# A change to a kernel

A Trainium2 kernel in raw Bass. Each change is traced through the code before it is run; then its result is given, and at the end why.

## The inputs

From the reference program:

~~~python
kernel_name = 'mk_lm_tower_d1_tok_ids768_r4_78b94b'
~~~

The reference program's inputs, by name, type and shape:

~~~text
x: int32 [16, 128]
mask_BS_i1_0: int32 [16, 128]
L0_tok_word_emb: float32 [50257, 192]
L0_tok_pos_emb: float32 [512, 192]
L0_tok_type_emb: float32 [2, 192]
L0_tok_ln_gamma: float32 [192]
L0_tok_ln_beta: float32 [192]
L0_attn_w_qkv: float32 [576, 192]
L0_attn_w_proj: float32 [192, 192]
L0_attn_b_proj: float32 [192]
L0_ffn_Wsc: float32 [192, 4]
L0_ffn_bsc: float32 [4]
L0_ffn_W1c: float32 [4, 192, 768]
L0_ffn_b1c: float32 [4, 768]
L0_ffn_W2c: float32 [4, 768, 192]
L0_ffn_b2c: float32 [4, 192]
L0_ffn_Wsu: float32 [192, 4]
L0_ffn_bsu: float32 [4]
L0_ffn_W1u: float32 [4, 192, 768]
L0_ffn_b1u: float32 [4, 768]
L0_ffn_W2u: float32 [4, 768, 192]
L0_ffn_b2u: float32 [4, 192]
~~~

## The kernel

This version passes the check below. Parts that the changes do not touch are left out, as marked.

~~~python
from contextlib import ExitStack
import concourse.bass as bass
from concourse import mybir
F32 = mybir.dt.float32
F16 = mybir.dt.float16
BF16 = mybir.dt.bfloat16
I32 = mybir.dt.int32
ALU = mybir.AluOpType
ACT = mybir.ActivationFunctionType
AX = mybir.AxisListType.X
ds = bass.ds
P = 128
SEQS = 16
NT = SEQS
# ... lines 15 to 17 left out
DX = 2 * P
HEADS = 12
HD = D // HEADS
RG = 4
CH = HEADS // RG
QC = CH * P
# ... lines 24 to 26 left out
E = 4
CAP = N // E
LAG = 6
# ... lines 30 to 32 left out
EPS = 1e-5
# ... lines 34 to 47 left out
def upto(engine, semaphore, count):
    if not isinstance(count, int) or count > 0:
        engine.wait_ge(semaphore, count)
def clip(count, most):
    return min(count, most) if isinstance(count, int) else count
def within(i, n):
    return not isinstance(i, int) or 0 <= i < n
def build(nc, ids, types, word, pos, type_emb, gamma, beta, wqkvp, b_proj,
          wr, wexp, b1, b2, xrows, out):
    with ExitStack() as ctx:
        def sb(name, shape, dt):
            return ctx.enter_context(nc.sbuf_tensor(name, shape, dt))
# ... lines 60 to 62 left out
        before = sb("before", [P, P], F16)
# ... lines 64 to 67 left out
        minus_half = sb("minus_half", [P, 3], F32)
# ... lines 69 to 82 left out
        wr_sb = sb("wr_sb", [P, 2, 2 * E], F32)
# ... lines 84 to 90 left out
        stage = sb("stage", [P, 4096], F32)
        w1_f = sb("w1_f", [P, 2, 2 * F], F32)
        e_w = sb("e_w", [P, 2 * E, W1], F16)
        e_2 = sb("e_2", [P, 2 * E, W2], F32)
        masked = sb("masked", [P, F], F16)
        w1 = sb("w1", [P, 2, W1], F16)
        h = sb("h", [P, NT, D], F32)
        row_xs = sb("row_xs", [P, P], F16)
        bias_h = sb("bias_h", [P, 2, D], F16)
# ... lines 100 to 106 stand in the diff
        t_hi = sb("t_hi", [P, 2 * DX], F16)
        t_lo = sb("t_lo", [P, 2 * DX], F16)
        warm = sb("warm", [1, 1], F32)
        q_sb = sb("q_sb", [P, 2, QW], F32)
        k_sb = sb("k_sb", [P, 2, QC], F32)
        v_sb = sb("v_sb", [P, 2, HEADS, 2 * HD], F32)
        o_t = sb("o_t", [P, QC], F32)
        negmax = sb("negmax", [P, RG, CH], F32)
        probs = sb("probs", [P, RG, CH, P], F32)
        probs_t = sb("probs_t", [P, RG, CH, P], F32)
        rden = sb("rden", [P, HEADS, 1], F32)
        h2 = sb("h2", [P, 2, D], F32)
        xg = sb("xg", [P, GB, DX], F32)
        xg_hi = sb("xg_hi", [P, 2, DX], F16)
        xg_lo = sb("xg_lo", [P, 2, DX], F16)
        yb = sb("yb", [P, D], F32)
        y = sb("y", [P, YB, D], F32)
        xn2 = sb("xn2", [P, 2, DX], F32)
        x2t = sb("x2t", [P, 2, P], F32)
        logits = sb("logits", [P, NT, 2 * E], F32)
# ... lines 127 to 138 left out
        first = sb("first", [P, R2], F32)
# ... lines 140 to 159 left out
        slot_lo = sb("slot_lo", [P, NT], I32)
        slot_lf = sb("slot_lf", [P, NT], F32)
        valid = sb("valid", [P, NT], F32)
        tokv = sb("tokv", [P, NT], F32)
        scv = sb("scv", [P, NT], F32)
        scale_c = scale[:, :].rearrange("p (i r) -> p i r", r=2)[:, :, 0]
        e_2h = e_2[:, :, :].bitcast(F16)
        h_all = h[:, :, :].rearrange("p t d -> p (t d)")
        w2_f = [probs[:, :, :, :].rearrange("p r c k -> p (r c k)")[:, 0:W2],
# ... lines 169 to 174 stand in the diff
        oh_s = st[:, 0:N // 2].bitcast(F16).rearrange("p (t s) -> p t s", t=NT)
        at0 = N // 2 + 3 * F
        oh_t = st[:, at0:at0 + NT * TC].rearrange("p (i t) -> p i t", i=NT)
        oh_m = st[:, at0 + NT * TC:at0 + 2 * NT * TC].bitcast(F16).rearrange("p (i a t) -> p i a t", i=NT, a=2)
        inv = sb("inv", [P, 2, TC], F32)
        empty = sb("empty", [P, TC], F32)
        out_f = sb("out_f", [P, TC], F32)
        experts = sb("experts", [1, TT], I32)
        idx_in = sb("idx_in", [P, TT], I32)
# ... lines 184 to 186 left out
        bank = ctx.enter_context(nc.psum_tensor("bank", [P, 8, 512], F32))
        V_BANK, X2_BANK, T_BANK, Q_BANK = 4, 5, 6, 7
# ... lines 189 to 203 left out
        s_mv = [sem(f"s_mv{n}") for n in range(3)]
        s_ve, s_rs = sem("s_ve"), sem("s_rs")
        s_hg, s_h, s_bias, s_xn = sem("s_hg"), sem("s_h"), sem("s_bias"), sem("s_xn")
        s_T, s_Thi, s_Tlo = sem("s_T"), sem("s_Thi"), sem("s_Tlo")
        s_Q, s_K, s_VY, s_R = sem("s_Q"), sem("s_K"), sem("s_VY"), sem("s_R")
        s_q, s_k = sem("s_q"), sem("s_k")
# ... lines 210 to 213 left out
        s_PT = [sem(f"s_PT{r}") for r in range(RG)]
        s_PTe = [sem(f"s_PTe{r}") for r in range(RG)]
        s_OT, s_OB = sem("s_OT"), sem("s_OB")
        s_O, s_rd, s_att = sem("s_O"), sem("s_rd"), sem("s_att")
        s_xn2 = sem("s_xn2")
        s_X2, s_x2t, s_lg = sem("s_X2"), sem("s_x2t"), sem("s_lg")
# ... lines 220 to 233 left out
        wide = lambda t: t.rearrange("p t d -> p (t d)")
# ... lines 235 to 239 left out
        def lookup(engine, found, first, n):
            got = nc.values_load_multi_w_load_instructions(
                experts[0:1, ds(first, n)], engines=[engine], min_val=0, max_val=2 * E - 1,
                skip_runtime_bounds_check_because="a count of E - 1 comparisons, plus 0 or E")[1]
            for m in range(n):
                found[first + m] = got[m]
        block = ctx.enter_context(nc.Block())
        @block.sync
        def _(sp):
            sp.dma_start(ids_sb[:, :], ids).then_inc(s_ids, 16)
            sp.dma_start(pos_sb[:, :], pos).then_inc(s_emb, 16)
            sp.dma_start(wide(ty[:, :, :]), type_emb.broadcast_to([P, 2 * D])).then_inc(s_emb, 16)
# ... lines 252 to 258 left out
            sp.dma_start(wr_sb[:, :, :], wr).then_inc(s_biases, 16)
# ... lines 260 to 268 left out
            def body(i):
# ... lines 270 to 274 left out
                if within(n, NT):
                    sp.wait_ge(s_h2, n + 1)
                    upto(sp, s_out0, 16 * n)
                    sp.dma_start(out[ds(n * P, P), :], h2[:, n % 2, :]).then_inc(s_out0, 16)
                if i == NT + 3:
                    for r in range(RG):
                        sp.wait_ge(s_PT[r], NT)
                    sp.wait_ge(s_O, NT)
# ... lines 283 to 286 left out
                if within(n, NT):
                    sp.wait_ge(s_xn2, n + 1)
                    upto(sp, s_x, 32 * n)
                    sp.dma_start(xrows[ds(n * P, P), 0:D], xn2[:, n % 2, 0:D]).then_inc(s_x, 16)
                    sp.dma_start(xrows[ds(n * P, P), D:DX], xn2[:, n % 2, P:D]).then_inc(s_x, 16)
            each_step(body)
            sp.dma_start(wide(b2_sb[:, :, :]), b2.broadcast_to([P, 2 * E * D])).then_inc(s_b2, 16)
# ... lines 294 to 296 left out
        def _(pool):
            pool.memset(minus_half[:, :], -0.5).then_inc(s_const, 1)
# ... lines 299 to 306 left out
            pool.wait_ge(s_const, 3)
            pool.memset(low_rows[P // 2:P, :], XS).then_inc(s_const, 1)
            pool.wait_ge(s_const, 4)
            pool.iota(low_heads_i[:, :], pattern=[[0, 1]], base=0, channel_multiplier=1).then_inc(s_const, 1)
            def word_rows(n):
                pool.indirect_dma_start(
                    out=h[:, n, :], out_offset=None, in_=word,
                    in_offset=bass.IndirectOffsetOnAxis(ap=ids_sb[:, n:n + 1], axis=0)).then_inc(s_word[n % 4], 16)
            def embedding(n):
# ... lines 316 to 328 stand in the diff
                at = (n + 1) % 2
                for lo, to in ((0, 0), (P, D)):
                    pool.tensor_scalar(xn[:, n % 2, to:to + D - lo], h[:, n, lo:], mv[:, at, 1, 0:1], rstd[:, at, 1:2],
                                       ALU.subtract, ALU.mult).then_inc(s_xn, 1)
            def second_norm(n):
                if n == NT - 1:
                    return
                pool.wait_ge(s_rs, n + LAG + 1)
                upto(pool, s_X2, n - 1)
                upto(pool, s_x, 32 * (n - 1))
                at = (n + LAG) % 2
                pool.tensor_scalar(xn2[:, n % 2, 0:D], h2[:, n % 2, :], mv[:, at, 2, 0:1], rstd[:, at, 2:3],
                                   ALU.subtract, ALU.mult).then_inc(s_xn2, 1)
# ... lines 342 to 349 left out
            roots(0)
            embedding(2)
            roots(1)
            word_rows(3)
            roots(2)
            first_norm(1)
            embedding(3)
            word_rows(4)
            word_rows(5)
            embedding(4)
            for table, pattern, base, each in ((iota_s, [[1, P]], 0, 0), (iota_t, [[1, TC]], 0, 0),
                                               (token1, [[P, NT]], 1, 1), (iota_m, [[1, STEPS]], 1, 0),
                                               (ranked, [[-1, E]], E, 0), (iota_r, [[P, NT]], 0, 0)):
# ... lines 363 to 380 stand in the diff
                               scale_c.unsqueeze(2).broadcast_to([P, NT, TC]), ALU.mult).then_inc(s_pperm, 1)
            pool.wait_ge(s_x, 32 * NT)
            pool.wait_ge(s_out0, 16 * NT)
            def gather(g):
                if g in (0, TC):
                    pool.wait_ge(s_route, 1 + (g == TC))
                upto(pool, s_XT, g - GB + 1)
                pool.indirect_dma_start(
                    out=xg[:, g % GB, :], out_offset=None, in_=xrows,
                    in_offset=bass.IndirectOffsetOnAxis(ap=idx_in[:, g:g + 1], axis=0)).then_inc(s_gather[g % GB], 16)
            def scatter(o):
# ... lines 392 to 397 left out
                pool.indirect_dma_start(
                    out=out, out_offset=bass.IndirectOffsetOnAxis(ap=idx_out[:, o:o + 1], axis=0),
                    in_=y[:, o % YB, :], in_offset=None, bounds_check=N - 1, oob_is_err=False,
                    compute_op=ALU.add).then_inc(s_scatter[o % YB], 16)
# ... lines 402 to 411 left out
        def _(act_e):
# ... lines 413 to 427 left out
            def queries(n):
                if within(n, NT):
                    act_e.wait_ge(s_Q, n + 1)
                    act_e.activation(q_sb[:, n % 2, :], bank[:, Q_BANK, 0:QW], ACT.Copy,
                                     scale=UN * SCORE).then_inc(s_q, 1)
            def exps(n, r):
                if within(n, NT):
                    act_e.wait_ge(s_max[r], n + 1)
                    upto(act_e, s_PT[r], n)
                    for c in range(CH):
                        ins = act_e.activation(probs[:, r, c, :], bank[:, r, c * P:(c + 1) * P], ACT.Exp,
# ... lines 439 to 445 stand in the diff
                                     bank[:, r, 0:QC], ACT.Copy).then_inc(s_PTe[r], 1)
            def rows_hi(n):
# ... lines 448 to 453 stand in the diff
                if within(n, NT):
# ... lines 455 to 463 stand in the diff
                    act_e.wait_ge(s_O, n + 1)
                    upto(act_e, s_OB, n)
                    act_e.activation(o_t[:, :], bank[:, Q_BANK, 0:QC], ACT.Copy).then_inc(s_OT, 1)
            def halves_hi(i):
# ... lines 468 to 486 stand in the diff
            act_e.activation(warm[:, :], ident[0:1, 0:1], ACT.Gelu).then_inc(s_warm, 1)
            act_e.wait_ge(s_warm, 2)
            for x in range(E):
                act_e.wait_ge(s_second[x], 16)
                act_e.activation(e_2h[:, E + x, 0:W2], w2_f[x], ACT.Copy, scale=XS).then_inc(s_2hi, 1)
            def expert_hi(t):
                act_e.wait_ge(s_XT, t + 1)
                upto(act_e, s_H[1], t - 1)
                act_e.activation(xg_hi[:, t % 2, :], bank[:, 4, 0:DX], ACT.Copy,
# ... lines 496 to 500 left out
            for t in range(TT):
# ... lines 502 to 510 left out
                for half in range(2):
                    act_e.wait_ge(s_H[half], t + 1)
                    for f in range(half * 3, half * 3 + 3):
                        ins = act_e.activation(
                            act[:, par, f * P:(f + 1) * P],
                            bank[:, 2 * par + half, (f % 3) * P:(f % 3 + 1) * P],
                            ACT.Gelu, bias=b1_sb[:, ds(found[t], 1), f:f + 1].rearrange("p a b -> p (a b)"),
# ... lines 518 to 523 left out
        def _(dve):
# ... lines 525 to 531 left out
            dve.tensor_scalar(masks[:, 0:1], low_heads_i[:, :], -UN / HD, UN, ALU.mult, ALU.add).then_inc(s_dconst, 1)
            dve.wait_ge(s_dconst, 2)
            for c in range(2):
                rows = slice(c * (P // 2), (c + 1) * (P // 2))
                dve.tensor_copy(masks[rows, 2:3], masks[rows, c:c + 1]).then_inc(s_dconst, 1)
            dve.wait_ge(s_dconst, 4)
            dve.memset(mv[:, :, :, :].rearrange("p a m c -> p (a m c)"), 1.0).then_inc(s_zero, 1)
            for n in range(2):
                dve.memset(xn2[:, n, D:DX], 1.0).then_inc(s_zero, 1)
            dve.wait_ge(s_emb, 16 * 3)
            dve.tensor_tensor(pos_sb[:, :], pos_sb[:, :], ty[:, 0, :], ALU.add).then_inc(s_pt, 1)
# ... lines 543 to 564 left out
            def projection_bias_2():
                dve.wait_ge(s_bias, 6)
                stt(out=bias_m[:, 1, :], in0=bias_h[:, 1, :], scalar=ident[:, 1:2], in1=bias_m[:, 0, :], op0=ALU.mult,
                    op1=ALU.add).then_inc(s_bias, 1)
                dve.tensor_tensor(bias_f[:, 1, :], bias_f[:, 1, :], bias_h[:, 1, :], ALU.subtract).then_inc(s_bias, 1)
                dve.wait_ge(s_bias, 8)
                stt(out=bias_rows[:, :], in0=bias_f[:, 1, :], scalar=ident[:, 2:3], in1=bias_m[:, 1, :], op0=ALU.mult,
                    op1=ALU.add).then_inc(s_bias, 1)
# ... lines 573 to 577 left out
                dve.wait_ge(s_whi, 2)
                stt(out=w_mix[:, a:b], in0=st[:, AC + a:AC + b], scalar=XS, in1=w_tmp[:, a:b], op0=ALU.mult,
                    op1=ALU.subtract).then_inc(s_wsplit, 1)
            def bn_stats(m, source, ready, n):
                if within(n, NT):
                    dve.wait_ge(ready, n + 1)
                    dve.bn_stats(out=stats[:, m, :], in_=source).then_inc(s_st[m], 1)
            def bn_aggr(m, n, at, used, count):
                if within(n, NT):
# ... lines 587 to 592 stand in the diff
                high = masked[:, :] if n % 2 else e_w[:, x, 0:F]
                stt(out=e_w[:, x, F + n % 2 * F:2 * F + n % 2 * F], in0=w1_f[:, x % 2, n % 2 * F:(n % 2 + 1) * F],
                    scalar=XS, in1=high, op0=ALU.mult, op1=ALU.subtract).then_inc(s_esplit, 1)
            def maxima(n, r):
                if within(n, NT):
                    dve.wait_ge(s_S[r // 2], n + 1)
                    upto(dve, s_P[r], n)
                    dve.tensor_reduce(negmax[:, r, :], bank[:, r, 0:QC].rearrange("p (c k) -> p c k", c=CH),
                                      AX, ALU.max, negate=True).then_inc(s_max[r], 1)
            def type_rows(n):
                if within(n, NT):
                    dve.wait_ge(s_add, n + 1)
                    stt(out=h[:, n, :], in0=ty[:, 1, :], scalar=types_f[:, n:n + 1], in1=h[:, n, :], op0=ALU.mult,
                        op1=ALU.add).then_inc(s_e, 1)
            def scaled(n):
                if within(n, NT):
                    if n == 0:
                        dve.wait_ge(s_small, 16 * 2)
                    dve.wait_ge(s_mv[0], n + 1)
                    stt(out=h[:, n, :], in0=h[:, n, :], scalar=mv[:, n % 2, 0, 0:1], in1=gamma_sb[:, :],
                        op0=ALU.subtract, op1=ALU.mult).then_inc(s_hg, 1)
            def embedded(n):
                if within(n, NT):
                    dve.wait_ge(s_rs, n + 1)
                    dve.wait_ge(s_hg, n + 1)
                    stt(out=h[:, n, :], in0=h[:, n, :], scalar=rstd[:, n % 2, 0:1], in1=beta_sb[:, :],
                        op0=ALU.mult, op1=ALU.add).then_inc(s_h, 1)
            def rows_lo(n):
                if within(n, NT + 3):
                    dve.wait_ge(s_Thi, n + 1)
                    lo, hi = (0 if within(n, NT) else DX), (2 * DX if within(n - 3, NT) else DX)
                    stt(out=t_lo[:, lo:hi], in0=bank[:, T_BANK, lo:hi], scalar=XS, in1=t_hi[:, lo:hi],
                        op0=ALU.mult, op1=ALU.subtract).then_inc(s_Tlo, 1)
            def keys_out(n):
                if within(n, NT):
                    dve.wait_ge(s_K, n + 1)
                    upto(dve, s_S[RG - 1], n - 1)
                    dve.tensor_tensor(k_sb[:, n % 2, 0:QW].rearrange("p (c k) -> p c k", c=2),
                                      bank[:, T_BANK, 0:P].unsqueeze(1).broadcast_to([P, 2, P]),
                                      masks[:, 0:2].unsqueeze(2).broadcast_to([P, 2, P]), ALU.mult).then_inc(s_k, 1)
                    dve.tensor_scalar(k_sb[:, n % 2, QW:], bank[:, T_BANK, P:QW], masks[:, 2:3], None,
                                      ALU.mult).then_inc(s_k, 1)
            def values_out(n):
                if within(n, NT):
                    dve.wait_ge(s_VY, n + 1)
                    upto(dve, s_O, n - 1)
                    dve.tensor_scalar(v_sb[:, n % 2, :, 0:HD],
                                      bank[:, V_BANK, 0:D].rearrange("p (h e) -> p h e", h=HEADS),
                                      UN * VS, None, ALU.mult).then_inc(s_v, 1)
            def normalised(n):
                if within(n, NT):
                    dve.wait_ge(s_OB, n + 1)
                    o = bank[:, X2_BANK, 0:QC].rearrange("p (h e) -> p h e", h=HEADS)
                    dve.reciprocal(rden[:, :, :], o[:, :, HD:HD + 1]).then_inc(s_rd, 1)
                    dve.wait_ge(s_rd, n + 1)
                    upto(dve, s_T, n + 3)
                    for h0, at in ((0, 0), (P // HD, D)):
                        g = HEADS - h0
                        dve.tensor_tensor(att[:, at:at + g * HD].rearrange("p (h e) -> p h e", h=g),
                                          o[:, h0:HEADS, 0:HD], rden[:, h0:HEADS, :].broadcast_to([P, g, HD]),
                                          ALU.mult).then_inc(s_att, 1)
            def residual(n):
                if within(n, NT):
                    dve.wait_ge(s_VY, n + 4)
                    upto(dve, s_out0, 16 * (n - 1))
                    upto(dve, s_xn2, n - 1)
                    stt(out=h2[:, n % 2, :], in0=bank[:, V_BANK, D:2 * D], scalar=UN / VS,
                        in1=h[:, n, :], op0=ALU.mult, op1=ALU.add).then_inc(s_h2, 1)
            def logits_out(n):
                if within(n, NT):
                    if n < NT - 3:
# ... lines 664 to 671 stand in the diff
            def maxima(n, r):
                if within(n, NT):
                    dve.wait_ge(s_S[r], n + 1)
# ... lines 675 to 680 stand in the diff
                bn_stats(1, h[:, n % NT, :], s_h, n)
            def last_second_norm():
                n = NT - 1
                at = (n + LAG) % 2
                dve.wait_ge(s_rs, n + LAG + 1)
                dve.wait_ge(s_X2, n - 1)
                dve.wait_ge(s_x, 32 * (n - 1))
                dve.wait_ge(s_xn2, n)
                dve.tensor_scalar(xn2[:, n % 2, 0:D], h2[:, n % 2, :], mv[:, at, 2, 0:1], rstd[:, at, 2:3],
                                  ALU.subtract, ALU.mult).then_inc(s_xn2, 1)
            def stats_of_h2(n):
                bn_stats(2, h2[:, n % 2, :], s_h2, n)
            def first_rows():
                dve.wait_ge(s_rs, 2)
                for lo, to in ((0, 0), (P, D)):
# ... lines 696 to 731 stand in the diff
                if i in (-1, 0, 1):
                    projection_bias(i + 1)
            each_step(body)
            count = [1]
            def own(*written):
                for ins in written:
                    ins.then_inc(s_r, 1)
                count[0] += len(written)
                dve.wait_ge(s_r, count[0])
            by_router = logits[:, :, :].rearrange("p i (r e) -> p (i r) e", r=2)
# ... lines 742 to 747 left out
            first_c = first[:, :].rearrange("p (i r) -> p i r", r=2)[:, :, 0]
# ... lines 749 to 752 left out
            dve.wait_ge(s_lg, NT)
# ... lines 754 to 758 left out
            own(dve.tensor_reduce(first[:, :], chosen[:, :, :], AX, ALU.max))
            dve.tensor_tensor(ohx[:, 0:NT, :], chosen_c, spread(first_c, NT), ALU.is_equal).then_inc(s_ohx, 1)
            own(dve.tensor_tensor(oh[:, :, :], chosen[:, :, :], spread(first[:, :], R2), ALU.is_equal))
            dve.wait_ge(s_ex, 1)
            own(dve.tensor_reduce(den[:, :], ex[:, :, :], AX, ALU.add),
# ... lines 764 to 772 left out
            def route_in():
# ... lines 774 to 777 left out
                own(dve.tensor_tensor(late[:, 2, :, :], late[:, 0, :, :], late[:, 1, :, :], ALU.add))
                own(dve.tensor_reduce(dropped[:, :], late[:, 2, :, :], AX, ALU.add))
                dve.tensor_tensor(ohx[:, 0:NT, :], oh_r[:, :, 1, :], spread(dropped[:, :], NT),
                                  ALU.mult).then_inc(s_ohx, 1)
            def route_kept():
                dve.wait_ge(s_ohx, 2)
                own(dve.tensor_reduce(valid[:, :], ohx[:, 0:NT, :], AX, ALU.add))
# ... lines 785 to 787 left out
            def route_ranks(u):
# ... lines 789 to 792 left out
                with nc.allow_low_precision(reason="sums of one whole number and zeros"):
                    own(dve.tensor_reduce(ends[:, 0, E:], held[:, :, :], AX, ALU.add),
                        dve.tensor_reduce(slot_i[:, 0, :], pos3[:, :, :], AX, ALU.add))
                own(dve.tensor_tensor(ends[:, 1, E:], ends[:, 0, E:], ends[:, 0, E - 1:2 * E - 1], ALU.add),
                    dve.tensor_scalar(slot_lo[:, :], slot_i[:, 0, :], P - 1, None, ALU.bitwise_and))
            def route_tiles(u):
                own(dve.tensor_tensor(ends[:, 2, E:], ends[:, 1, E:], ends[:, 1, E - 2:2 * E - 2], ALU.add),
                    dve.tensor_copy(slot_lf[:, :], slot_lo[:, :]))
                own(stt(out=pos2[:, :, :], in0=in_order(ends[:, 2, E - 1:2 * E - 1], NT),
                        scalar=float(P), in1=pre, op0=ALU.mult, op1=ALU.add))
                own(dve.tensor_tensor(pos3[:, :, :], pos2[:, :, :], ohx[:, 0:NT, :], ALU.mult))
                with nc.allow_low_precision(reason="sums of one whole number and zeros"):
                    own(dve.tensor_reduce(slot_i[:, 1, :], pos3[:, :, :], AX, ALU.add))
                own(dve.tensor_scalar(slot_hi[:, :], slot_i[:, 1, :], 7, None, ALU.logical_shift_right))
            def route_experts(u):
# ... lines 808 to 810 left out
                own(dve.tensor_reduce(tile_e[:, 0:n_t], ge[:, 0:n_t, :], AX, ALU.add))
                own(dve.tensor_scalar(experts[0:1, t0:t0 + n_t], tile_e[0:1, 0:n_t], float(E * u), None, ALU.add))
# ... lines 813 to 827 left out
            def route_out(u):
                n_t, t0 = (TC, 0) if u == 0 else (TU, TC)
                dve.wait_ge(s_inv, u + 1)
                dve.tensor_scalar(idx_in[:, t0:t0 + n_t], bank[:, 7, 256:256 + n_t], -1.0, 0.0, ALU.add,
# ... lines 832 to 836 left out
                own(stt(out=out_f[:, 0:n_t], in0=inv[:, 0, 0:n_t], scalar=-1.0, in1=empty[:, 0:n_t],
                        op0=ALU.add, op1=ALU.add))
# ... lines 839 to 850 left out
            def thresholds(level):
# ... lines 852 to 858 left out
                if level < LEVELS:
                    own(stt(out=cand[:, now, :, :], in0=iota_m[:, :].unsqueeze(1).broadcast_to([P, E, STEPS]),
                            scalar=2.0 ** (-3 - 4 * level),
                            in1=passed[:, now, :, STEPS:].broadcast_to([P, E, STEPS]), op0=ALU.mult, op1=ALU.add))
# ... lines 863 to 866 left out
            def ranks_in():
# ... lines 868 to 871 left out
                own(dve.tensor_reduce(n_over[:, :], over[:, :, :].rearrange("p i e -> p e i"), AX, ALU.add))
                own(dve.tensor_copy(rkx[:, NT, :], n_over[:, :]))
                dve.tensor_tensor(rkx[:, 0:NT, :], same[:, :, :], oh_r[:, :, 0, :], ALU.mult).then_inc(s_rkx, 1)
            def copy_w1(t):
                upto(dve, s_H[1], t - 1)
                dve.tensor_copy(w1[:, t % 2, :], wide(e_w[:, ds(found[t], 1), 0:W1])).then_inc(s_w1, 1)
            def rows_lo(t):
                dve.wait_ge(s_xhi, t + 1)
                stt(out=xg_lo[:, t % 2, :], in0=bank[:, 4, 0:DX], scalar=XS,
                    in1=xg_hi[:, t % 2, :], op0=ALU.mult, op1=ALU.subtract).then_inc(s_xlo, 1)
            def rows_out(o):
# ... lines 883 to 886 left out
                if o < TC:
                    dve.tensor_tensor(yb[:, :], bank[:, 5, 0:D], wide(b2_sb[:, ds(found[o], 1), :]), ALU.add).then_inc(s_yb, 1)
                else:
                    stt(out=yb[:, :], in0=bank[:, 5, 0:D], scalar=1.0 / (XS * GS), in1=wide(b2_sb[:, ds(found[o], 1), :]),
                        op0=ALU.mult, op1=ALU.add).then_inc(s_yb, 1)
# ... lines 892 to 945 left out
        def _(pe):
            pe.wait_ge(s_const, 5)
            def transposed(b, at, rows):
                pe.transpose(bank[:, b, at:at + P], rows[:, 0:P], ident[:, :])
                return pe.transpose(bank[:, b, at + P:at + DX], rows[:, P:DX], ident[:, :])
# ... lines 951 to 956 left out
            x0h, x1h = t_hi[:, 0:P], t_hi[:, P:DX]
            x0l, x1l = t_lo[:, 0:P], t_lo[:, P:DX]
            a0h, a1h = t_hi[:, DX:DX + P], t_hi[:, DX + P:]
            a0l, a1l = t_lo[:, DX:DX + P], t_lo[:, DX + P:]
            def scores(n):
                if within(n, NT):
                    pe.wait_ge(s_q, n + 1)
                    pe.wait_ge(s_k, 2 * (n + 1))
                    for r in range(RG):
                        upto(pe, s_PTe[r], n)
                    for c in range(CH):
                        cols = slice(c * P, (c + 1) * P)
                        of = c // 2 * P
                        for r in range(RG):
                            rows = slice(32 * r, 32 * r + 32)
                            ins = pe.matmul(bank[:, r, cols], q_sb[rows, n % 2, of:of + P], k_sb[rows, n % 2, cols],
# ... lines 973 to 977 left out
                    hi, lo, mix = parts(base_col + c * P, P)
                    ins = five(bank[:, b, c * P:(c + 1) * P],
                               ((hi, x0h), (lo, x0h), (hi, x0l), (mix, x1h), (mix, x1l)))
                ins.then_inc(done, 1)
            def turn(n, r):
                if within(n, NT):
                    pe.wait_ge(s_P[r], n + 1)
                    for c in range(CH):
                        ins = pe.transpose(bank[:, r, c * P:(c + 1) * P], probs[:, r, c, :], ident[:, :])
                    ins.then_inc(s_PT[r], 1)
            def embedded_t(n, first):
                if within(n, NT + 3):
                    if first:
                        upto(pe, s_k, 2 * clip(n, NT))
                        upto(pe, s_Tlo, n)
                    if within(n, NT):
                        pe.wait_ge(s_xn, 2 * n + 2)
                        ins = transposed(T_BANK, 0, xn[:, n % 2, :])
                        if not first or n < 3:
                            ins.then_inc(s_T, 1)
            def attended_t(n, first):
                if within(n, NT):
                    if first:
                        upto(pe, s_k, 2 * clip(n + 3, NT))
                        upto(pe, s_Tlo, n + 3)
                    pe.wait_ge(s_att, 2 * (n + 1))
                    ins = transposed(T_BANK, DX, att[:, :])
                    if not first or n + 3 >= NT:
                        ins.then_inc(s_T, 1)
            def second_t(n):
                if within(n, NT):
                    pe.wait_ge(s_xn2, n + 1)
                    upto(pe, s_x2t, n)
                    pe.wait_ge(s_att, 2 * clip(n + 3, NT))
                    ins = transposed(X2_BANK, 0, xn2[:, n % 2, :])
                    ins.then_inc(s_X2, 1)
            def weighted(n):
                if within(n, NT):
                    for r in range(RG):
                        pe.wait_ge(s_PTe[r], n + 1)
                    pe.wait_ge(s_v, n + 2)
                    pe.wait_ge(s_q, clip(n + 2, NT))
                    upto(pe, s_OT, n)
                    for c in range(CH):
                        for r in range(RG):
                            ins = pe.matmul(bank[32 * r:32 * r + 32, Q_BANK, c * P:(c + 1) * P],
                                            v_sb[:, n % 2, HEAD[RG * c + r], :], probs_t[:, r, c, :],
                                            start=True, stop=True)
                    ins.then_inc(s_O, 1)
# ... lines 1027 to 1030 left out
                        pe.wait_ge(s_wsplit, 2)
                    heads_of(QW, T_BANK, s_K)
            def queries_of(n):
                if within(n, NT):
                    upto(pe, s_OT, n - 1)
                    heads_of(0, Q_BANK, s_Q)
            def turned_back(n):
                if within(n, NT):
                    pe.wait_ge(s_OT, n + 1)
                    upto(pe, s_x2t, n - 2)
# ... lines 1041 to 1046 stand in the diff
                    upto(pe, s_h2, clip(m - 3, NT))
                    upto(pe, s_lg, m - 5)
                    if m == 0:
                        pe.wait_ge(s_wsplit, 4)
                    if within(m, NT):
                        hi, lo, mix = parts(2 * QW, D)
                        ins = five(bank[:, V_BANK, 0:D],
                                   ((x0h, hi), (x0h, lo), (x0l, hi), (x1h, mix), (x1l, mix)))
                    if within(m - 3, NT):
                        pe.wait_ge(s_Tlo, m + 1)
                        if m == 3:
                            pe.wait_ge(s_bias, 9)
                        hi, lo, mix = parts(2 * QW + D, D)
                        to = bank[:, V_BANK, D:2 * D]
                        pe.matmul(to, row_xs[:, :], bias_rows[:, :], start=True, stop=False)
                        for lhs, rhs in ((a0h, hi), (a0h, lo), (a0l, hi), (a1h, mix)):
                            pe.matmul(to, lhs, rhs, start=False, stop=False)
                        ins = pe.matmul(to, a1l, mix, start=False, stop=True)
# ... lines 1065 to 1092 stand in the diff
                pe.matmul(at, before[:, :], of[:, :, :].rearrange("p i e -> p (i e)"), start=True, stop=False)
                for n in range(NT):
                    pe.matmul(bank[:, 7, (n + 1) * E:(NT + 1) * E], ones[:, :],
                              of[:, n:n + 1, :].broadcast_to([P, NT - n, E]), start=False, stop=False,
                              skip_group_check=True)
                ins = pe.matmul(at, ones[:, :], of[:, NT:, :].broadcast_to([P, NT + 1, E]), start=False, stop=True)
                ins.then_inc(done, 1)
            def invert(u):
                n_t = TC if u == 0 else TU
                pe.wait_ge(s_perm, u + 1)
                if u == 0:
                    pe.wait_ge(s_pperm, 1)
                at = bank[:, 7, 256:256 + 2 * n_t].rearrange("p (a t) -> p a t", a=2)
                for n in range(NT):
                    ins = pe.matmul(at, oh_s[:, n, :], oh_m[:, n, :, 0:n_t], start=(n == 0), stop=(n == NT - 1))
# ... lines 1108 to 1122 left out
            for t in range(TT + 1):
# ... lines 1124 to 1143 left out
                if t < TT:
                    x0h, x1h = xg_hi[:, par, 0:P], xg_hi[:, par, P:DX]
                    x0l, x1l = xg_lo[:, par, 0:P], xg_lo[:, par, P:DX]
# ... lines 1147 to 1155 left out
                if 0 <= t - 1:
# ... lines 1157 to 1162 left out
                    if o >= TC:
                        pe.wait_ge(s_glo, o - TC + 1)
                        for c in range(FC):
                            ah, al = act_hi[:, o % 2, c * P:(c + 1) * P], act_lo[:, o % 2, c * P:(c + 1) * P]
                            wh, wl = (wide(e_2h[:, ds(found[o], 1), n * W2 + c * D:n * W2 + (c + 1) * D])
# ... lines 1168 to 1171 left out
                    for c in range(FC if o < TC else 0):
                        ins = pe.matmul(to, act[:, 1 - par, c * P:(c + 1) * P],
                                        wide(e_2[:, ds(found[o], 1), c * D:(c + 1) * D]),
# ... lines 1175 to 1177 left out
def kernel(**inputs):
# ... lines 1179 to 1214 left out
    args.append(nc.dram_tensor("xrows", (N, DX), mb.dt.float32).ap())
# ... lines 1216 to 1219 left out
~~~

## The check

Each version is built for the chip and then run in the instruction-level simulator with its race detector on. The run must end, and the outputs must be finite and agree with the reference within bounds. A version can fail by a data race, a semaphore race, a deadlock, NaN or inf, wrong values, a read of memory that it has not written, or a refusal by the build. The simulator fills memory that was never written with NaN and refuses most reads of bytes that still belong to an earlier tile.

## Change 1, to the kernel above

~~~diff
--- before.py
+++ after.py
@@ -100,7 +100,7 @@
         bias_rows = sb("bias_rows", [P, D], F16)
         stats = sb("stats", [P, 3, 6], F32)
         mv = sb("mv", [P, 2, 3, 2], F32)
-        vare = sb("vare", [P, 3], F32)
+        vare = sb("vare", [P, 2, 3], F32)
         rstd = sb("rstd", [P, 2, 3], F32)
         xn = sb("xn", [P, 2, DX], F32)
         att = sb("att", [P, DX], F32)
@@ -169,6 +169,7 @@
                 probs_t[:, :, :, :].rearrange("p r c k -> p (r c k)")[:, 0:W2], h_all[:, 0:W2], h_all[:, W2:2 * W2]]
         act_hi = v_sb[:, :, :, :].rearrange("p a h e -> p a (h e)").bitcast(F16)
         act_lo = k_sb[:, :, :].bitcast(F16)
+        x2t_last = att[:, :].rearrange("p (a t) -> p a t", a=2)
         st = stage
         bias_f = st[:, 2 * AC:2 * AC + 2 * D].rearrange("p (a d) -> p a d", a=2)
         bias_m = st[:, 2 * AC + 2 * D:2 * AC + 4 * D].rearrange("p (a d) -> p a d", a=2)
@@ -316,13 +317,9 @@
                 pool.wait_ge(s_word[n % 4], 16 * (n // 4 + 1))
                 pool.tensor_tensor(h[:, n, :], h[:, n, :], pos_sb[:, :], ALU.add).then_inc(s_add, 1)
             def roots(n):
-                upto(pool, s_mv[0], clip(n + 1, NT))
-                upto(pool, s_mv[1], clip(n, NT))
-                upto(pool, s_mv[2], n - LAG + 1)
-                pool.tensor_scalar(vare[:, :], mv[:, n % 2, :, 1], EPS, None, ALU.add).then_inc(s_ve, 1)
                 upto(pool, s_h, clip(n - 1, NT))
                 pool.wait_ge(s_ve, n + 1)
-                pool.tensor_tensor(rstd[:, n % 2, :], vare[:, :], minus_half[:, :], ALU.pow).then_inc(s_rs, 1)
+                pool.tensor_tensor(rstd[:, n % 2, :], vare[:, n % 2, :], minus_half[:, :], ALU.pow).then_inc(s_rs, 1)
             def first_norm(n):
                 pool.wait_ge(s_rs, n + 2)
                 upto(pool, s_T, n - 1)
@@ -363,18 +360,16 @@
                 pool.iota(table[:, :], pattern=pattern, base=base, channel_multiplier=each,
                           allow_small_or_imprecise_dtypes=True).then_inc(s_const, 1)
             def body(i):
-                if i < -1:
-                    return
-                if within(i + 4, NT + LAG):
-                    roots(i + 4)
-                if within(i + 3, NT):
-                    first_norm(i + 3)
-                if 3 <= i + 7 < NT:
+                if 6 <= i + 7 < NT:
                     word_rows(i + 7)
-                if within(i - 2, NT):
-                    second_norm(i - 2)
-                if within(i + 6, NT):
+                if 5 <= i + 6 < NT:
                     embedding(i + 6)
+                if 3 <= i + 5 < NT + LAG:
+                    roots(i + 5)
+                if 2 <= i + 4 < NT:
+                    first_norm(i + 4)
+                if within(i - 1, NT):
+                    second_norm(i - 1)
             each_step(body)
             pool.wait_ge(s_pperm_in, 1)
             pool.tensor_tensor(oh_m[:, :, 1, 0:TC], oh_t[:, :, 0:TC],
@@ -439,7 +434,7 @@
                                                bias=negmax[:, r, c:c + 1], scale=1.0)
                     ins.then_inc(s_P[r], 1)
             def turned(n, r):
-                if within(n, NT):
+                if within(n, NT - 1):
                     act_e.wait_ge(s_PT[r], n + 1)
                     upto(act_e, s_O, n)
                     act_e.activation(probs_t[:, r, :, :].rearrange("p c k -> p (c k)"),
@@ -448,6 +443,7 @@
                 if within(n, NT + 3):
                     act_e.wait_ge(s_T, n + 1)
                     upto(act_e, s_VY, n)
+                    upto(act_e, s_Q, clip(n, NT))
                     lo, hi = (0 if within(n, NT) else DX), (2 * DX if within(n - 3, NT) else DX)
                     act_e.activation(t_hi[:, lo:hi], bank[:, T_BANK, lo:hi], ACT.Copy, scale=XS).then_inc(s_Thi, 1)
             def second_rows(n):
@@ -455,9 +451,12 @@
                     act_e.wait_ge(s_X2, n + 1)
                     if n < NT - 2:
                         upto(act_e, s_VY, n + 5)
+                    elif n < NT - 1:
+                        act_e.wait_ge(s_R, 1)
                     else:
-                        act_e.wait_ge(s_R, n - NT + 3)
-                    act_e.activation(x2t[:, :, :].rearrange("p a t -> p (a t)"), bank[:, X2_BANK, 0:DX],
+                        act_e.wait_ge(s_T, NT + 3)
+                    rows = x2t if n < NT - 1 else x2t_last
+                    act_e.activation(rows[:, :, :].rearrange("p a t -> p (a t)"), bank[:, X2_BANK, 0:DX],
                                      ACT.Copy).then_inc(s_x2t, 1)
             def attended(n):
                 if within(n, NT):
@@ -468,19 +467,19 @@
                 if i in at_step:
                     piece_hi(at_step[i])
             def body(i):
+                turned(i - 2, 0)
+                turned(i - 2, 2)
+                turned(i - 2, 1)
+                turned(i - 2, 3)
+                rows_hi(i)
+                halves_hi(i)
+                second_rows(i - 5)
                 exps(i - 1, 0)
                 attended(i - 2)
+                exps(i - 1, 2)
+                exps(i - 1, 3)
                 exps(i - 1, 1)
-                exps(i - 1, 3)
-                exps(i - 1, 2)
                 queries(i)
-                turned(i - 1, 1)
-                turned(i - 1, 0)
-                turned(i - 1, 2)
-                turned(i - 1, 3)
-                halves_hi(i)
-                rows_hi(i + 1)
-                second_rows(i - 4)
             each_step(body)
             act_e.wait_ge(s_shifted, 1)
             act_e.activation(ex[:, :, :], lg[:, :, :], ACT.Exp).then_inc(s_ex, 1)
@@ -587,6 +586,13 @@
                     upto(dve, used, count)
                     dve.wait_ge(s_st[m], n + 1)
                     dve.bn_aggr(out=mv[:, at, m, :], in_=stats[:, m, :]).then_inc(s_mv[m], 1)
+            def variances(n):
+                if within(n, NT + LAG):
+                    upto(dve, s_mv[0], clip(n + 1, NT))
+                    upto(dve, s_mv[1], clip(n, NT))
+                    upto(dve, s_mv[2], n - LAG + 1)
+                    upto(dve, s_rs, n - 1)
+                    dve.tensor_scalar(vare[:, n % 2, :], mv[:, n % 2, :, 1], EPS, None, ALU.add).then_inc(s_ve, 1)
             def piece_lo(n):
                 x = n // 2
                 dve.wait_ge(s_ehi, n + 1)
@@ -664,8 +670,8 @@
                         dve.wait_ge(s_VY, n + 6)
                     else:
                         dve.wait_ge(s_R, n - NT + 4)
-                    dve.tensor_copy(wide(logits[:, ds(n, 1), :]),
-                                    bank[:, V_BANK, QC:QC + 2 * E]).then_inc(s_lg, 1)
+                    at = bank[:, V_BANK, QC:QC + 2 * E] if n < NT - 2 else bank[:, n - NT + 2, 0:2 * E]
+                    dve.tensor_copy(wide(logits[:, ds(n, 1), :]), at).then_inc(s_lg, 1)
             def halves_lo(i):
                 if i in at_step:
                     piece_lo(at_step[i])
@@ -675,6 +681,10 @@
                     upto(dve, s_P[r], n)
                     dve.tensor_reduce(negmax[:, r, :], bank[:, r, 0:QC].rearrange("p (c k) -> p c k", c=CH),
                                       AX, ALU.max, negate=True).then_inc(s_max[r], 1)
+            def turned_last(r):
+                dve.wait_ge(s_PT[r], NT)
+                dve.wait_ge(s_O, NT - 1)
+                dve.tensor_copy(probs_t[:, r, :, :].rearrange("p c k -> p (c k)"), bank[:, r, 0:QC]).then_inc(s_PTe[r], 1)
             def stats_of_e(n):
                 bn_stats(0, h[:, n % NT, :], s_e, n)
             def stats_of_h(n):
@@ -696,36 +706,39 @@
                     dve.tensor_scalar(xn[:, 0, to:to + D - lo], h[:, 0, lo:], mv[:, 1, 1, 0:1], rstd[:, 1, 1:2],
                                       ALU.subtract, ALU.mult).then_inc(s_xn, 1)
             def body(i):
+                if i == NT:
+                    for r in (0, 2, 1, 3):
+                        turned_last(r)
+                maxima(i, 0)
+                maxima(i, 2)
+                variances(i + 3)
                 if i == -2:
                     first_rows()
-                bn_aggr(2, i - 3, (i - 3 + LAG) % 2, s_xn2, i - 3 - 1)
-                maxima(i, 3)
-                if i <= NT:
-                    logits_out(i - 5)
-                maxima(i, 2)
-                values_out(i)
-                keys_out(i + 1)
-                normalised(i - 1)
-                type_rows(i + 4)
-                scaled(i + 3)
-                halves_lo(i)
-                embedded(i + 3)
-                stats_of_e(i + 4)
-                stats_of_h(i + 3)
-                residual(i - 2)
                 if i == NT + 2:
                     last_second_norm()
-                if i >= NT:
+                    logits_out(NT - 3)
+                maxima(i, 3)
+                scaled(i + 3)
+                maxima(i, 1)
+                type_rows(i + 4)
+                keys_out(i + 1)
+                values_out(i + 1)
+                residual(i - 2)
+                embedded(i + 3)
+                normalised(i - 1)
+                halves_lo(i)
+                stats_of_e(i + 4)
+                stats_of_h2(i - 2)
+                stats_of_h(i + 3)
+                bn_aggr(2, i - 2, (i - 2 + LAG) % 2, s_xn2, i - 3)
+                bn_aggr(0, i + 4, (i + 4) % 2, s_rs, i + 3)
+                if i != NT + 1:
                     logits_out(i - 4)
-                bn_aggr(1, i + 3, (i + 3 + 1) % 2, s_xn, 2 * (i + 3 - 1))
-                stats_of_h2(i - 2)
-                bn_aggr(0, i + 4, (i + 4) % 2, s_rs, i + 4 - 1)
+                bn_aggr(1, i + 3, (i + 4) % 2, s_xn, 2 * (i + 2))
                 if i == -2:
                     split_lo(0, 2 * QW)
                     split_mix(0, 2 * QW)
-                maxima(i + 1, 0)
                 rows_lo(i + 2)
-                maxima(i + 1, 1)
                 if i == -2:
                     split_lo(2 * QW, AC)
                     split_mix(2 * QW, AC)
@@ -1041,6 +1054,11 @@
                     for c in range(CH):
                         ins = pe.transpose(bank[:, X2_BANK, c * P:(c + 1) * P], o_t[:, c * P:(c + 1) * P], ident[:, :])
                     ins.then_inc(s_OB, 1)
+            def router(n, at):
+                pe.wait_ge(s_x2t, n + 1)
+                rows = x2t if n < NT - 1 else x2t_last
+                pe.matmul(at, rows[:, 0, :], wr_sb[:, 0, :], start=True, stop=False)
+                return pe.matmul(at, rows[:, 1, :], wr_sb[:, 1, :], start=False, stop=True)
             def values_of(m):
                 if within(m, NT + 5):
                     upto(pe, s_v, clip(m, NT) + 1)
@@ -1065,28 +1083,29 @@
                         if m - 3 == NT - 1:
                             ins.then_inc(s_VY, 1)
                             pe.wait_ge(s_h2, NT)
-                    if within(m - 5, NT):
+                    if within(m - 5, NT - 2):
                         if m == 5:
                             pe.wait_ge(s_biases, 16 * 2)
-                        pe.wait_ge(s_x2t, m - 4)
-                        at = bank[:, V_BANK, QC:QC + 2 * E]
-                        pe.matmul(at, x2t[:, 0, :], wr_sb[:, 0, :], start=True, stop=False)
-                        ins = pe.matmul(at, x2t[:, 1, :], wr_sb[:, 1, :], start=False, stop=True)
-                    ins.then_inc(s_VY if m < NT + 2 else s_R, 1)
+                        ins = router(m - 5, bank[:, V_BANK, QC:QC + 2 * E])
+                    if m < NT + 3:
+                        ins.then_inc(s_VY if m < NT + 2 else s_R, 1)
+                    if m == NT + 4:
+                        router(NT - 2, bank[:, 0, 0:2 * E]).then_inc(s_R, 1)
+                        router(NT - 1, bank[:, 1, 0:2 * E]).then_inc(s_R, 1)
             def body(i):
+                turn(i - 1, 2)
+                turn(i - 1, 1)
                 turn(i - 1, 3)
-                turn(i - 1, 2)
-                values_of(i)
-                embedded_t(i + 1, True)
-                attended_t(i - 2, False)
+                attended_t(i - 2, True)
+                embedded_t(i + 1, False)
+                second_t(i - 4)
                 scores(i)
-                second_t(i - 4)
                 weighted(i - 1)
                 keys_of(i + 1)
-                turn(i, 0)
+                values_of(i + 1)
                 turned_back(i - 1)
                 queries_of(i + 1)
-                turn(i, 1)
+                turn(i, 0)
             each_step(body)
             def counts(of, done):
                 at = bank[:, 7, 0:(NT + 1) * E]
~~~

### Trace

1. Hunks in order.
- `vare` becomes [P, 2, 3]; the growth is 12 bytes per partition.
- `x2t_last` is a view of `att`.
- Pool `roots` loses its three `s_mv` waits and the add; `rstd` now reads `vare[:, n % 2, :]`.
- Pool `body` is reordered and shifted: `roots(i + 5)`, `first_norm(i + 4)`, `second_norm(i - 1)`.
- ACT: `turned` stops at NT - 2, `rows_hi` gains a wait on `s_Q`, `second_rows` gets a last-row destination, and the body is reordered with `rows_hi(i)` and `second_rows(i - 5)`.
- DVE: new `variances` and `turned_last`, `logits_out` reads banks 0 and 1 for the last two rows, and the body is reordered.
- PE: new `router`, a new tail in `values_of`, and a reordered body in which `attended_t(i - 2, True)` comes before `embedded_t(i + 1, False)`. Before, these were `embedded_t(i + 1, True)` and then `attended_t(i - 2, False)`.

2. `vare` handshake. Can `variances(n)` overwrite a slot that Pool still reads? It waits `upto(dve, s_rs, n - 1)`, so roots 0..n-2 are done, and `roots(n - 2)` is the last reader of slot n % 2. Pool reads after `pool.wait_ge(s_ve, n + 1)`. For n = 0 the only wait that counts is `s_mv[0]` at 1, an increment by a DVE instruction later in the queue than the memset of `mv`. The Trainium skill gives VectorE a strict FIFO queue but warns that a same-engine read after write needs a semaphore; that wait is such a semaphore. Closed.

3. `mv` slots in step i. `variances(i + 3)` needs stream 0 of i+3, stream 1 of i+2 and stream 2 of i-3. All three are written in step i-1 by `bn_aggr(0, i + 4, ...)`, `bn_aggr(1, i + 3, ...)` and `bn_aggr(2, i - 2, ...)`. Overwrites wait on `s_rs`, `s_xn` and `s_xn2` with the old counts in terms of n. Closed.

4. Pool ranges. The printed preamble ends with `roots(2)`, `first_norm(1)`, `embedding(4)`, `word_rows(5)`. The body starts at roots 3, first_norm 2, embedding 5 and word_rows 6, with no gap and no repeat. `rstd` slot 1, read by `first_rows` on DVE, is next written by `roots(3)`, which waits `s_h` at 2; `embedded(1)` follows `first_rows` in DVE step -2. Closed.

5. Does start-up deadlock? DVE step -2 ends in `rows_lo(0)`, which waits `s_Thi` at 1. That comes from ACT `rows_hi(0)` in step 0, which needs `s_T` at 1 from PE step -1, `embedded_t(0)`, which needs `s_xn` at 2 from `first_rows` earlier in DVE step -2. `first_rows` needs `roots(1)`, which needs `variances(1)` just before it. No cycle. In step 1, `weighted(0)` needs `turned(0, r)` in ACT step 2, which needs only `turn(0, r)` from PE steps 0 and 1. No cycle there either.

6. Count of `s_T`. `embedded_t(n, False)` increments for every n in 0..15. `attended_t(n, True)` increments only where n + 3 >= 16, so for n = 13, 14, 15. The total is 19 = NT + 3, as `rows_hi` expects. The increment is on the second transposer of each pair, which is right for the new order.

7. The waits that go with the flag. In `embedded_t` the waits `upto(pe, s_k, 2 * clip(n, NT))` and `upto(pe, s_Tlo, n)` stand under `if first:`. With False they are never issued. In `attended_t` the same pair stands under `if first:` but inside `if within(n, NT):`. At PE step i its n is i - 2. Which steps lose both? Step -1 (embedded 0, attended -3), step 0 (embedded 1, attended -2) and step 1 (embedded 2, attended -1). From step 2 on, `attended_t(0, True)` waits `s_k` at 6 and `s_Tlo` at 3, which covers `embedded_t(3)`.

8. Does embedded 1 need the wait? In PE step -1, `keys_of(0)` does `heads_of(QW, T_BANK, s_K)`, leaving the keys in bank 6. DVE `keys_out(0)`, in DVE step -1, reads `bank[:, T_BANK, 0:P]` and `bank[:, T_BANK, P:QW]` and increments `s_k` to 2. In PE step 0, `embedded_t(1, False)` runs `transposed(T_BANK, 0, xn[:, 1, :])`, which writes columns 0..255 of that bank. Its only wait is `pe.wait_ge(s_xn, 4)`.

9. Does some other PE wait order it behind `keys_out(0)`? Between `keys_of(0)` and the transpose stand `values_of(0)`, `turned_back(-2)`, `queries_of(0)` and `turn(-1, ...)`.
- `values_of(0)` waits `s_v` at 1 and `s_wsplit` at 4. The split is in DVE step -2. An `s_v` of 1 cannot stand for `values_out(0)`, since `weighted(n)` asks `s_v` at n + 2 for row n; and `values_out(0)` itself needs `values_of(0)`.
- `queries_of(0)` waits `s_OT` at -1, which is nothing.
- The turns and `turned_back` are outside `within`.
- `scores(0)` waits `s_k` at 2, but it is issued after `embedded_t(1, False)`.

Lines 951-956, 973-977 and 1027-1030 are left out; a wait issued inside `keys_of(0)` ahead of its own matmuls could not follow `keys_out(0)`, which reads their result.

10. Does `s_xn` at 4 imply it? The third and fourth increments are `first_norm(1)` on Pool, after `s_rs` at 3, hence `roots(2)`, hence `s_ve` at 3, hence `variances(2)`. That is near the head of DVE step -1, and `keys_out(0)` comes later in the same step. `first_norm(1)` can therefore finish while `keys_out(0)` still waits for `s_K`. Nothing orders the PE write after the DVE read.

11. Trip two repeats it. `embedded_t(2, False)` in PE step 1 must follow `keys_out(1)`, in DVE step 0. It waits `s_xn` at 6, which goes back to `variances(3)`, ahead of `keys_out(1)` in that step. The turns before it wait `s_P`, which goes back to `maxima(0, r)`, also ahead of `keys_out(1)`. So it is open as well.

12. Consequence. TensorE writes and VectorE reads one bank in the same quadrants with no order. The Trainium skill's PSUM page says hardware does not arbitrate this and that it raises a collision, with wrong data to the reader. Even without overlap in time, the keys could be replaced by transposed rows.

13. Remaining places, briefly. `x2t_last` in `att` is written after `s_T` at NT + 3, so the last `attended_t` has read it. `turned_last` copies PSUM to SBUF in fp32 on DVE, which is legal, after `s_PT[r]` at NT and `s_O` at NT - 1. The tail `router` writes to banks 0 and 1 come after `s_PTe` at NT waited by `weighted(NT - 1)`. `logits_out(NT - 3)` is called once, since `if i != NT + 1` skips the other call. No further fault appears.

14. Weighing. The missing order at `embedded_t(1, False)` against `keys_out(0)` is there on every schedule and is met in the first steps, before any tail code. No deadlock shows before it. The forecast is a data race in PSUM bank 6, with wrong values only as its consequence.

Verdict before the run: it fails with a data race (chance of passing: 5 in 100).

### Result

The version failed with a data race.

~~~text
PsumBankConflict: PSUM bank conflict (core 0): DVE READ(bank) and the earlier PE WRITE(bank) both use PSUM bank 6, partitions 0-31, and nothing orders them: the earlier instruction is PE instruction #29 and engine DVE is only synchronized with PE instructions through #12.
Prior Instruction I-5432 :  PE Matmult out=[dt.float32@bank_set+3200:[[4096, 128], [1, 128]]] in=[dt.float32@ident_set:[[128, 128], [1, 128]], dt.float32@xn_set+384:[[512, 128], [1, 128]]] start_tensor_calc=True stop_tensor_calc=True is_transpose=True tile_size=(128, 128) tile_position=(0, 0)  update:S[s_T]++1
Current Instruction I-3344 : DVE TensorTensor wait:S[s_K]>=1 out=[dt.float32@k_sb_set:[[768, 128], [1, 256]]] in=[dt.float32@bank_set+3072:[[4096, 128], [0, 2], [1, 128]], dt.float32@masks_set:[[3, 128], [1, 2], [0, 128]]] op=AluOpType.mult  update:S[s_k]++1
~~~

## Trying a fix

Steps 7 and 8 found it: PE `I-5432` (offset 3200 in bank 6, `xn` 384) ends `embedded_t(1, False)`; DVE `I-3344`, waiting `s_K` at 1, is `keys_out(0)`. Rows below 3 need their waits back. Separately, the last `s_lg` wait must not count row 14.

~~~diff
--- before.py
+++ after.py
@@ -1001,5 +1001,5 @@
             def embedded_t(n, first):
                 if within(n, NT + 3):
-                    if first:
+                    if first or n < 3:
                         upto(pe, s_k, 2 * clip(n, NT))
                         upto(pe, s_Tlo, n)
@@ -1064,5 +1064,5 @@
                     upto(pe, s_v, clip(m, NT) + 1)
                     upto(pe, s_h2, clip(m - 3, NT))
-                    upto(pe, s_lg, m - 5)
+                    upto(pe, s_lg, clip(m - 5, NT - 2))
                     if m == 0:
                         pe.wait_ge(s_wsplit, 4)
~~~

Rows 1 and 2 now wait for `keys_out` of the row before; `scores` asks the same count next, so no cycle arises. The race hid a deadlock: `values_of(20)` waits `s_lg` at 15, while `logits_out(14)` waits `s_R` at 2 from the router matmuls behind that wait. The clip leaves 14, enough for `V_BANK`; the last two routers use banks 0 and 1. Left-out lines remain the main risk. Chance of passing: 85 in 100.

The patched version passed the check.

The pass confirms that the patched version runs to its end with no race reported and agrees with the reference; it was not run on a chip. The patch cures the race: rows 1 and 2 again get the waits that the later rows have through `attended_t`. It gives up no part of the change. The `s_lg` hunk was not tested alone, so the deadlock rests on the printed lines.

## Why change 1 failed

The rule comes from the Trainium skill's PSUM page: two engines that use one bank and quadrant must be ordered by a semaphore. In the kernel before the change, `embedded_t(i + 1, True)` issued the waits on `s_k` and `s_Tlo` for each row from 1 on, whether or not an attended row went with it.

A chip would be harmed too. If the accesses overlap, the page measures `PSUM_COLLISION` and mostly wrong data for the reader; if the transpose lands before the read, as in this run, `keys_out(0)` reads transposed rows in place of keys.

The trace in hindsight. Steps 7 to 10 decided it. The result bears out step 10; the run stopped before step 11's second trip.

Step 13 is false: "No further fault appears". At m = NT + 4 = 20, `upto(pe, s_lg, m - 5)` asks for 15, so `logits_out(14)` must be done. That call waits `s_R` at 14 - 16 + 4 = 2. `s_R` has 1 from m = 18, and its next increments are the two `router` calls issued after the `s_lg` wait. By the printed lines this is a deadlock; no run showed it, because the race came first. The patched version removes it with `clip(m - 5, NT - 2)`, which asks for 14.

Step 5 is wrong that DVE step -2 "ends in `rows_lo(0)`": `split_lo(2 * QW, AC)` and `split_mix(2 * QW, AC)` follow it, which makes no cycle. Step 9's argument about the left-out lines covers `keys_of(0)` but not `queries_of(0)`, which runs `heads_of` too; the result settles that.

To carry over. When a first/second flag is swapped between two calls that share a PSUM bank, list the boundary steps where the call that now holds the waits falls outside its range guard. When work moves to a later step, recheck any wait ahead of it for a count that this work must produce.
